# Reordering of the pipeline's fill and drain steps on the scalar, vector and tensor engines

A Trainium2 kernel in raw Bass, reviewed for correctness before it was run.

## The reference

~~~python
import numpy as np
import jax
import jax.numpy as jnp
def _softmax(x, axis=-1):
    return jax.nn.softmax(x, axis=axis)
def _gelu(x):
    return jax.nn.gelu(x, approximate=True)
def _silu(x):
    return jax.nn.silu(x)
def _sigmoid(x):
    return jax.nn.sigmoid(x)
def _layernorm(x, axis=-1, eps=1e-05):
    m = jnp.mean(x, axis=axis, keepdims=True)
    v = jnp.var(x, axis=axis, keepdims=True)
    return (x - m) / jnp.sqrt(v + eps)
def _scatter_add(tgt, idx, src, axis=0):
    return tgt.at[idx].add(src)
def _segment_sum(src, seg, n):
    return jax.ops.segment_sum(src, seg, n)
kernel_name = 'mk_adj_resnorm_d2_adj_r2_e45fdf'
def setup_inputs(seed: int=0):
    np.random.seed(seed)
    _w = jnp.asarray
    def _rec_inputs():
        import jax
        import jax.numpy as jnp
        _gk = jax.random.key(seed)
        x = -0.001547 + 1.001 * jax.random.normal(jax.random.fold_in(_gk, 1), (64, 128, 128), jnp.float32)
        _a = jax.random.bernoulli(jax.random.fold_in(_gk, 2), 0.015625, (64, 128, 128))
        _a = jnp.logical_or(_a, jnp.swapaxes(_a, -1, -2))
        _a = jnp.logical_or(_a, jnp.eye(128, dtype=bool))
        _af = _a.astype(jnp.float32)
        _af = _af * jax.random.uniform(jax.random.fold_in(_gk, 3), (64, 128, 128), jnp.float32, 0.05, 5.99996)
        adj = _af
        return (x, adj)
    x, adj = _rec_inputs()
    def _L0_gnn_setup():
        import jax, jax.numpy as jnp
        import numpy as np
        import math
        CUTOFF = 5.0
        LOG2 = math.log(2.0)
        def ssp(x):
            return jax.nn.softplus(x) - LOG2
        key = jax.random.key(seed)
        ks = jax.random.split(key, 12)
        B, A, C, F, R = (4, 256, 128, 128, 20)
        x = jax.random.normal(ks[0], (B, A, C), dtype=jnp.float32)
        d_ij = jax.random.uniform(ks[1], (B, A, A), dtype=jnp.float32) * 6.0
        widths = jnp.linspace(1.0, CUTOFF, R, dtype=jnp.float32)
        offsets = jnp.zeros((R,), dtype=jnp.float32)
        s = lambda k, shp: jax.random.normal(k, shp, dtype=jnp.float32) * 0.05
        w_in2f = s(ks[2], (C, F))
        fw1, fb1 = (s(ks[3], (R, F)), jnp.zeros((F,), jnp.float32))
        fw2, fb2 = (s(ks[4], (F, F)), jnp.zeros((F,), jnp.float32))
        ow1, ob1 = (s(ks[5], (F, C)), jnp.zeros((C,), jnp.float32))
        ow2, ob2 = (s(ks[6], (C, C)), jnp.zeros((C,), jnp.float32))
        return dict(x=x, d_ij=d_ij, widths=widths, offsets=offsets, w_in2f=w_in2f, fw1=fw1, fb1=fb1, fw2=fw2, fb2=fb2, ow1=ow1, ob1=ob1, ow2=ow2, ob2=ob2)
    _L0_gnn_all = _L0_gnn_setup()
    _L0_gnn_in = {k: v for k, v in _L0_gnn_all.items() if k in ('widths', 'offsets', 'w_in2f', 'fw1', 'fb1', 'fw2', 'fb2', 'ow1', 'ob1', 'ow2', 'ob2')}
    del _L0_gnn_all
    def _L1_gnn_setup():
        import jax, jax.numpy as jnp
        import numpy as np
        B, N, FIN, FOUT = (32, 512, 128, 128)
        NEG_SLOPE = 0.01
        key = jax.random.key(seed)
        k1, k2, k3, k4 = jax.random.split(key, 4)
        node_mat = jax.random.normal(k1, (B, N, FIN), dtype=jnp.float32)
        adj_mat = jax.random.uniform(k2, (B, N, N), dtype=jnp.float32)
        bound = 1.0 / np.sqrt(FIN)
        W = jax.random.uniform(k3, (FOUT, FIN), minval=-bound, maxval=bound, dtype=jnp.float32)
        b = jax.random.uniform(k4, (FOUT,), minval=-bound, maxval=bound, dtype=jnp.float32)
        return {'node_mat': node_mat, 'adj_mat': adj_mat, 'W': W, 'b': b}
    _L1_gnn_all = _L1_gnn_setup()
    _L1_gnn_in = {k: v for k, v in _L1_gnn_all.items() if k in ('W', 'b')}
    del _L1_gnn_all
    return {'x': x, 'adj': adj, 'L0_gnn_widths': _L0_gnn_in['widths'], 'L0_gnn_offsets': _L0_gnn_in['offsets'], 'L0_gnn_w_in2f': _L0_gnn_in['w_in2f'], 'L0_gnn_fw1': _L0_gnn_in['fw1'], 'L0_gnn_fb1': _L0_gnn_in['fb1'], 'L0_gnn_fw2': _L0_gnn_in['fw2'], 'L0_gnn_fb2': _L0_gnn_in['fb2'], 'L0_gnn_ow1': _L0_gnn_in['ow1'], 'L0_gnn_ob1': _L0_gnn_in['ob1'], 'L0_gnn_ow2': _L0_gnn_in['ow2'], 'L0_gnn_ob2': _L0_gnn_in['ob2'], 'L1_gnn_W': _L1_gnn_in['W'], 'L1_gnn_b': _L1_gnn_in['b']}
def reference(x, adj, L0_gnn_widths, L0_gnn_offsets, L0_gnn_w_in2f, L0_gnn_fw1, L0_gnn_fb1, L0_gnn_fw2, L0_gnn_fb2, L0_gnn_ow1, L0_gnn_ob1, L0_gnn_ow2, L0_gnn_ob2, L1_gnn_W, L1_gnn_b):
    import jax
    import jax.numpy as jnp
    def _L0_gnn_ref(x, d_ij, widths, offsets, w_in2f, fw1, fb1, fw2, fb2, ow1, ob1, ow2, ob2):
        import jax, jax.numpy as jnp
        import numpy as np
        import math
        CUTOFF = 5.0
        LOG2 = math.log(2.0)
        def ssp(x):
            return jax.nn.softplus(x) - LOG2
        coeff = -0.5 / (widths * widths)
        diff = d_ij[..., None] - offsets
        f_ij = jnp.exp(coeff * diff * diff)
        rcut = 0.5 * (jnp.cos(d_ij * (math.pi / CUTOFF)) + 1.0) * (d_ij < CUTOFF).astype(d_ij.dtype)
        y = x @ w_in2f
        W = ssp(f_ij @ fw1 + fb1) @ fw2 + fb2
        W = W * rcut[..., None]
        agg = jnp.einsum('bjf,bijf->bif', y, W)
        out = ssp(agg @ ow1 + ob1) @ ow2 + ob2
        return out
    def _L1_gnn_ref(node_mat, adj_mat, W, b):
        import jax, jax.numpy as jnp
        import numpy as np
        B, N, FIN, FOUT = (32, 512, 128, 128)
        NEG_SLOPE = 0.01
        n_neighbors = adj_mat.sum(axis=-1, keepdims=True)
        norm_adj = adj_mat / n_neighbors
        agg = jnp.einsum('bnm,bmf->bnf', norm_adj, node_mat)
        out = jnp.einsum('bnf,of->bno', agg, W) + b
        return jnp.where(out >= 0, out, NEG_SLOPE * out)
    x = _layernorm(x + _L0_gnn_ref(x, adj, L0_gnn_widths, L0_gnn_offsets, L0_gnn_w_in2f, L0_gnn_fw1, L0_gnn_fb1, L0_gnn_fw2, L0_gnn_fb2, L0_gnn_ow1, L0_gnn_ob1, L0_gnn_ow2, L0_gnn_ob2), axis=-1)
    x = _layernorm(x + _L1_gnn_ref(x, adj, L1_gnn_W, L1_gnn_b), axis=-1)
    return x
_drawn_inputs = setup_inputs
def setup_inputs(seed=0):
    import zlib
    import numpy as np
    out = dict(_drawn_inputs(seed))
    spreads = {'L0_gnn_offsets': (0.0, 0.1),
     'L0_gnn_fb1': (0.0, 0.1),
     'L0_gnn_fb2': (0.0, 0.1),
     'L0_gnn_ob1': (0.0, 0.1),
     'L0_gnn_ob2': (0.0, 0.1)}
    factors = {}
    for name, (base, spread) in spreads.items():
        noise = np.random.default_rng([zlib.crc32(name.encode()), seed]).standard_normal(out[name].shape)
        drawn = base * np.exp(spread * noise) if base else spread * noise
        out[name] = jnp.asarray(drawn.astype(out[name].dtype))
    for name, factor in factors.items():
        out[name] = (out[name] * factor).astype(out[name].dtype)
    return out
~~~

## The kernel before

This version passed the check below.

Parts that the change does not touch are left out, as marked.

~~~python
import math
from contextlib import ExitStack
import concourse.bass as bass
from concourse import mybir
F32 = mybir.dt.float32
BF16 = mybir.dt.bfloat16
U32 = mybir.dt.uint32
I32 = mybir.dt.int32
ALU = mybir.AluOpType
ACT = mybir.ActivationFunctionType
AX = mybir.AxisListType
B, N, C, R = 64, 128, 128, 20
PAIRS = B // 2
G = 2
TAB = 34
MAIN = 5
SLOTS = G * (MAIN + 1)
GROUPS, PER = SLOTS // 4, 4
RING = 3
UNROLL = 2 * RING
FIRST = 2 * C + 4 + R
PACKED = FIRST + 4 * C
CUTOFF = 5.0
LN2 = math.log(2.0)
CLAMP = 40.0
EPS = 1e-5
MAGIC = 1.5 * 2.0 ** 23
COS = [(-1.0) ** k * (math.pi / 10) ** (2 * k) / math.factorial(2 * k) for k in range(7)]
GRAPH_OF = [0, 0, 0, 0, 0, 0, 1, 1, 1, 1, 1, 1]
def build(nc, x, xT, adj, adjT, weights, biases, out):
    ctx = ExitStack()
    with ctx:
        def sb(name, shape, dt=F32):
            return ctx.enter_context(nc.sbuf_tensor(name, shape, dt))
        def pb(name, shape):
            return ctx.enter_context(nc.psum_tensor(name, shape, F32))
        def sem(name):
            return ctx.enter_context(nc.semaphore(name))
# ... lines 39 to 67 left out
        ADJ = sb("ADJ", [N, UNROLL, G * N])
        XT = sb("XT", [C, RING, G * N])
        KEY = sb("KEY", [N, G, N])
        KEY2 = sb("KEY2", [N, G, N])
        IDX = sb("IDX", [N, G, 16], U32)
# ... lines 73 to 75 left out
        SEL = sb("SEL", [N, G, N])
# ... lines 77 to 80 left out
        SV = sb("SV", [N, RING, 2, SLOTS])
        RC = sb("RC", [N, RING, SLOTS])
        VB = sb("VB", [N, SLOTS, 32])
# ... lines 84 to 86 left out
        YT = sb("YT", [N, RING, 2 * G, C + TAB])
        M0 = sb("M0", [N, RING, G * N])
        YW0 = sb("YW0", [N, RING, G, C])
        SQ = sb("SQ", [N, GROUPS * N])
        FT = sb("FT", [N, RING, GROUPS * N])
# ... lines 92 to 94 left out
        E = sb("E", [C, PER, GROUPS * N])
        S = sb("S", [C, RING, PER, GROUPS * N])
        P = sb("P", [N, GROUPS, PER * C])
        OH = sb("OH", [N, SLOTS, N])
        AGG = sb("AGG", [C, G * N])
        X = sb("X", [N, RING, G * C])
        XB = sb("XB", [N, RING, G * C])
        HM = sb("HM", [C, G * N])
        L2 = sb("L2", [C, G * N])
        S2 = sb("S2", [C, G * N])
        Z = sb("Z", [N, G * C])
# ... lines 106 to 111 left out
        ADN = sb("ADN", [N, RING, G * N])
# ... lines 113 to 116 left out
        U = sb("U", [N, G * C])
        V = sb("V", [N, G * C])
        Z2 = sb("Z2", [N, G * C])
        OUT = sb("OUT", [N, RING, G * C])
# ... lines 121 to 130 left out
        H = pb("H", [N, PER, 512])
        Wb = [pb(f"Wb{k}", [N, PER * C]) for k in range(2)]
        AG = pb("AG", [N, 512])
        M = pb("M", [N, 512])
        HH = H[:, :, 0:GROUPS * N]
        T1, T2, T3, T4 = (H[:, k, 0:G * N].rearrange("p (g c) -> p g c", g=G) for k in range(4))
        RANK = M[:, 504:506]
        GO = M[:, 0:G * (C + TAB)].rearrange("p (g c) -> p g c", g=G)
        def pair(t):
            return t.rearrange("p (g c) -> p g c", g=G)
        w_dma = sem("w_dma")
# ... lines 142 to 179 left out
        def wait(eng, which, value):
            if not isinstance(value, int) or value > 0:
                eng.wait_ge(which, value)
        block = ctx.enter_context(nc.Block())
        LAG = {"A": 0, "B1": 1, "B2": 2, "C1": 3, "N1": 4, "C2": 4, "N2": 5}
        AHEAD = 2
        def steps(eng, step, lag=LAG["N2"]):
            first = lag + 1
            rolls = (PAIRS - first) // UNROLL
            for t in range(first):
                step(t, t // UNROLL, t % UNROLL)
            with eng.Fori(0, rolls) as q:
                for k in range(UNROLL):
                    c = first + k
                    step(q * UNROLL + c, q + c // UNROLL, c % UNROLL)
            for t in range(first + UNROLL * rolls, PAIRS + lag):
                step(t, t // UNROLL, t % UNROLL)
        def on(t, stage):
            return not isinstance(t, int) or 0 <= t - LAG[stage] < PAIRS
        def w_bank(r, g):
            return (GROUPS * r + g) % 2
        def slot(r, lag=0):
            return (r - lag) % RING
        def turn(cyc, r, lag, ring=RING):
            return cyc * (UNROLL // ring) + (r - lag) // ring, (r - lag) % ring
        def load_a(sp, n, r):
            wait(sp, s["y_mm"], n - 2)
            sp.dma_start(XT[:, slot(r), :], xT[n]).then_inc(loadA[r], 16)
            wait(sp, s["key_ready"], n - 5)
            wait(sp, s["m0_ready"], n - 5)
# ... lines 210 to 219 left out
        def _(sp):
# ... lines 221 to 225 left out
            def step(t, cyc, r):
                def has(lag):
                    return not isinstance(t, int) or 0 <= t - lag < PAIRS
                if has(0) and not (isinstance(t, int) and t == 0):
                    load_a(sp, t, r)
                if has(LAG["B2"]):
                    load_x(sp, t - LAG["B2"], slot(r, LAG["B2"]))
                if has(LAG["C2"]):
                    load_d(sp, t - LAG["C2"], slot(r, LAG["C2"]))
                lag = LAG["N2"] + AHEAD
                if has(lag):
# ... lines 237 to 240 left out
            for r in range(RING):
                sp.wait_ge(stored[r], 16 * ((PAIRS - r + RING - 1) // RING))
            sp.wait_ge(flag_ready, 1)
            general = sp.value_load(flag_i[0:1, 0:1], min_val=0, max_val=1)
            with sp.If(general > 0):
                with sp.Fori(0, PAIRS) as n:
                    sp.dma_start(ADJ[:, 0, :], adjT[n]).then_inc(g_load, 16)
                    sp.dma_start(ADN[:, 0, :], adj[n]).then_inc(g_load, 16)
# ... lines 249 to 255 left out
        POOL_HOT = range(7, 12)
# ... lines 257 to 259 left out
        def _(pool):
# ... lines 261 to 263 left out
            def step(t, cyc, r):
                if on(t, "B2"):
# ... lines 266 to 269 left out
                    wait(pool, s["z_ready"], t - 4)
                    nc.gpsimd.tensor_tensor(pair(XB[:, rr, :]), pair(X[:, rr, :]),
                                            ob2_bc.unsqueeze(1).broadcast_to([N, G, C]), ALU.add).then_inc(s["xb_ready"], 1)
                    for q in POOL_HOT:
# ... lines 274 to 276 left out
                if on(t, "C2"):
                    rr = slot(r, 4)
                    wait(pool, s["v_ready"], t - 3)
                    wait(pool, s["out_ready"], t - 4)
                    nc.gpsimd.tensor_tensor(Z2[:], V[:], X1[:, rr, :], ALU.add).then_inc(s["z2_ready"], 1)
                if on(t, "A"):
                    wait(pool, s["slots_ready"], t + 1)
                    val = SV[:, slot(r), 0, :]
                    nc.gpsimd.tensor_tensor(usq[:], val, val, ALU.mult)
                    nc.gpsimd.tensor_scalar(live[:], val, 0.0, None, ALU.is_gt)
# ... lines 287 to 295 left out
                    nc.gpsimd.drain()
                    nc.gpsimd.tensor_tensor(RC[:, slot(r), :], acc[:], live[:], ALU.mult).then_inc(s["rc_ready"], 1)
                    if isinstance(t, int) and t == 0:
                        pool.wait_ge(v_setup, 1)
                    wait(pool, s["agg_mm"], t - 2)
                    wait(pool, s["y_ready"], t + 1)
                    nc.gpsimd.tensor_tensor(YW0[:, slot(r), :, :], YT[:, slot(r), 0:2 * G:2, 0:C],
                                            W0_bc[:].unsqueeze(1).broadcast_to([N, G, C]), ALU.mult).then_inc(s["yw0_ready"], 1)
                    nc.gpsimd.drain()
            steps(pool, step)
        def act_rstd(act, q, value, k0, k1):
            act.wait_ge(q["mv_ready"], value)
            nc.scalar.activation(lnv[:, k0:k1, :], mv[:, k0:k1, :, 1], ACT.Ln, bias=EPSC)
            nc.scalar.drain()
            nc.scalar.activation(rstd[:, k0:k1, :], lnv[:, k0:k1, :], ACT.Exp, scale=-0.5).then_inc(q["rs_ready"], 1)
        def act_norm(act, q, value, k, src, dst, done):
            act.wait_ge(q["shift_ready"], value)
            for g in range(G):
                last = nc.scalar.activation(dst[:, g * C:(g + 1) * C], src[:, g * C:(g + 1) * C], ACT.Identity,
                                            bias=shift[:, k, g:g + 1], scale=rstd[:, k, g:g + 1])
            last.then_inc(done, 1)
        def act_rowsum(act, q, n, rr):
            wait(act, q["rn_ready"], n)
            for g in range(G):
                last = nc.scalar.activation(scrap[:, g * N:(g + 1) * N], ADN[:, rr, g * N:(g + 1) * N], ACT.Identity, accum_out=ns[:, g:g + 1])
            last.then_inc(q["ns_ready"], 1)
        def act_a2(act, q, n):
            act.wait_ge(q["a2_mm"], n + 1)
            nc.scalar.copy(pair(A2[:]), T3).then_inc(q["a2_ready"], 1)
        @block.scalar
        def _(act):
            nc.scalar.preload_act_table_set("natural_log_exp_and_others")
            act.wait_ge(v_c0, 1)
            def w0_gauss():
                act.wait_ge(v_c1, 1)
                nc.scalar.activation(f0[:, 0:1], noff_c, ACT.Square)
                nc.scalar.drain()
                nc.scalar.activation(f0[:, 1:2], f0[:, 0:1], ACT.Exp, scale=coef_c).then_inc(a_c1, 1)
            def w0_soft():
                act.wait_ge(v_c2, 1)
                nc.scalar.activation(s0[:, 1:2], s0[:, 0:1], ACT.Exp)
                nc.scalar.drain()
                nc.scalar.activation(s0[:, 2:3], s0[:, 1:2], ACT.Ln, bias=0.5, scale=0.5).then_inc(a_c2, 1)
            def step(t, cyc, r):
                n1, n2 = on(t, "N1"), on(t, "N2")
                if on(t, "C1"):
                    act.wait_ge(s["agg_mm"], t - 2)
                    wait(act, s["ow1_mm"], t - 3)
                    nc.scalar.copy(AGG[:], AG[:, 0:G * N]).then_inc(s["agg_ready"], 1)
                if on(t, "A") or on(t, "C1"):
                    wait(act, s["flags_ready"], t)
                if on(t, "A"):
                    c, ra = turn(cyc, r, 0, UNROLL)
                    act.wait_ge(loadA[ra], c * 32 + 32)
                    nc.scalar.activation(negs[:], ADJ[:, ra, :], ACT.Relu, scale=-1.0,
                                         accum_out=news[:, 0:1]).then_inc(s["neg_ready"], 1)
                if on(t, "C2"):
                    c, rr = turn(cyc, r, 4)
                    act.wait_ge(loadD[rr], c * 16 + 16)
                    act_rowsum(act, s, t - 4, rr)
                if on(t, "A"):
                    act.wait_ge(s["y_mm"], t + 1)
                    wait(act, p_ready[2], t - 2)
                    nc.scalar.copy(YT[:, slot(r), 0:2 * G:2, 0:C], pair(M[:, 0:G * C])).then_inc(s["y_ready"], 1)
                if isinstance(t, int) and t == 0:
                    w0_gauss()
                    w0_soft()
                if n1 or n2:
                    act_rstd(act, s, t - 3, 0 if n1 else 1, 2 if n2 else 1)
                if on(t, "B1"):
                    act.wait_ge(s["h_mm"], t)
                    nc.scalar.activation(E[:, 0:2, :], HH[:, 0:2, :], ACT.Exp, bias=FB1)
                    act.wait_ge(s["hb_mm"], t)
                    nc.scalar.activation(E[:, 2:PER, :], HH[:, 2:PER, :], ACT.Exp, bias=FB1).then_inc(s["e_ready"], 1)
                if n1:
                    act_norm(act, s, t - 3, 0, Z, X1[:, slot(r, 4), :], s["x1_ready"])
                if n2:
                    c, rr = turn(cyc, r, 5)
                    if not isinstance(t, int) or t - 5 >= RING:
                        act.wait_ge(stored[rr], c * 16)
                    act_norm(act, s, t - 3, 1, Z2, OUT[:, rr, :], s["out_ready"])
                if on(t, "C1"):
                    act.wait_ge(s["ow1_mm"], t - 2)
                    nc.scalar.activation(pair(L2[:]), T1, ACT.Exp, bias=OB1, accum_out=news[:, 5:6]).then_inc(s["e2_ready"], 1)
                    wait(act, s["ow2_mm"], t - 3)
                    act.wait_ge(s["e2_ready"], t - 2)
                    nc.scalar.activation(S2[:], L2[:], ACT.Ln, bias=0.5, scale=0.5).then_inc(s["s2_ready"], 1)
                if on(t, "A"):
                    act.wait_ge(s["gather_mm"], t + 1)
                    nc.scalar.copy(YT[:, slot(r), 1:2 * G:2, :], GO).then_inc(s["yo_ready"], 1)
                if on(t, "C2"):
                    act_a2(act, s, t - 4)
                if on(t, "B1"):
                    act.wait_ge(s["e_ready"], t)
                    nc.scalar.activation(S[:, slot(r, 1), :, :], E[:], ACT.Ln, bias=0.5, scale=0.5).then_inc(s["s_ready"], 1)
                if on(t, "A"):
                    act.wait_ge(s["slots_ready"], t + 1)
                    wait(act, s["bcast_mm"], t)
                    nc.scalar.copy(VB[:], SV[:, slot(r), 0, :].unsqueeze(2).broadcast_to([N, SLOTS, 32])).then_inc(s["vb_ready"], 1)
                    act.wait_ge(s["bcast_mm"], t + 1)
                    nc.scalar.activation(SQ[:], M[:, 0:GROUPS * N], ACT.Square, bias=noff_c).then_inc(s["sq_ready"], 1)
                    nc.scalar.drain()
                    nc.scalar.activation(FT[:, slot(r), :], SQ[:], ACT.Exp, scale=coef_c).then_inc(s["f_ready"], 1)
            steps(act, step)
            act.wait_ge(flag_ready, 1)
            general = act.value_load(flag_i[0:1, 0:1], min_val=0, max_val=1)
            with act.If(general > 0):
                with act.Fori(0, PAIRS) as n:
                    act.wait_ge(g_load, n * 64 + 64)
                    for g in range(G):
                        act.wait_ge(gs["y_mm"], n * 2 + (g + 1))
                        nc.scalar.copy(YT[:, 0, 0, 0:C], M[:, 0:C]).then_inc(gs["y_ready"], 1)
                        with act.Fori(0, N // PER) as i:
                            m = n * (G * N // PER) + i + g * (N // PER)
                            act.wait_ge(gs["bcast"], m + 1)
                            nc.scalar.activation(SQ[:, 0:N], M[:, 0:N], ACT.Square, bias=noff_c)
                            nc.scalar.drain()
                            nc.scalar.activation(FT[:, 0, 0:N], SQ[:, 0:N], ACT.Exp, scale=coef_c).then_inc(gs["f"], 1)
                            act.wait_ge(gs["hm"], m + 1)
                            nc.scalar.activation(E[:, :, 0:N], E[:, :, 0:N], ACT.Exp)
                            nc.scalar.drain()
                            nc.scalar.activation(E[:, :, 0:N], E[:, :, 0:N], ACT.Ln, bias=0.5, scale=0.5).then_inc(gs["l"], 1)
                    act.wait_ge(gs["hm_ready"], n + 1)
                    nc.scalar.activation(L2[:], HM[:], ACT.Exp)
                    nc.scalar.drain()
                    nc.scalar.activation(L2[:], L2[:], ACT.Ln, bias=0.5, scale=0.5).then_inc(gs["l2_ready"], 1)
                    act_rstd(act, gs, n * 2 + 1, 0, 1)
                    act_norm(act, gs, n * 2 + 1, 0, Z, X1[:, 0, :], gs["x1_ready"])
                    act_rowsum(act, gs, n, 0)
                    act_a2(act, gs, n)
                    act_rstd(act, gs, n * 2 + 2, 1, 2)
                    act_norm(act, gs, n * 2 + 2, 1, Z2, OUT[:, 0, :], gs["out_ready"])
                act.nop()
        def v_residual(v, q, n, rr):
            v.wait_ge(q["ow2_mm"], n + 1)
            v.wait_ge(q["xb_ready"], n + 1)
            nc.vector.tensor_tensor(pair(Z[:]), T2, pair(XB[:, rr, :]), ALU.add).then_inc(q["z_ready"], 1)
        def v_stats(src, k):
            for g in range(G):
# ... lines 435 to 458 left out
        def _(v):
            nc.vector.memset(ones[:], 1.0)
            nc.vector.memset(ones_h[:], 1.0)
            nc.vector.memset(flags[:], 0.0)
            nc.vector.memset(news[:], 0.0)
            nc.vector.memset(YT[:, :, :, C + TAB - 1:C + TAB], 0.0)
            nc.vector.memset(EPSC, EPS)
            v.wait_ge(pool_consts, 2)
# ... lines 467 to 473 left out
            def columns():
# ... lines 475 to 477 left out
                nc.vector.tensor_scalar(FB1L, FB1, LN2, None, ALU.subtract)
                nc.vector.tensor_scalar(OB1L, OB1, LN2, None, ALU.subtract)
                nc.vector.drain()
                nc.vector.reciprocal(coef_c, coef_c)
# ... lines 482 to 486 left out
            def w0_columns():
                v.wait_ge(a_c2, 1)
                nc.vector.scalar_tensor_tensor(s0[:, 3:4], AG[:, 0:1], FB1L, s0[:, 2:3], ALU.add, ALU.max)
                nc.vector.drain()
                nc.vector.tensor_scalar(S2[:, 0:N], ones[:], s0[:, 3:4], None, ALU.mult).then_inc(v_c2, 1)
            def w0_rows():
                v.wait_ge(c_dma, 32)
# ... lines 494 to 513 left out
                nc.vector.drain()
                for t in range(PER):
                    last = nc.vector.tensor_copy(b2_rows[:, t, :], b2_sel[:])
                last.then_inc(v_setup, 1)
            def times_y(t, r, rr, g):
                v.wait_ge(w_mm[g], t - 1)
                wait(v, scat_mm[g], t - 2)
                y = YT[:, rr, :, 0:C]
                if g != 1:
                    y = YT[:, rr, g, 0:C].unsqueeze(1).broadcast_to([N, PER, C])
                nc.vector.tensor_tensor(P[:, g, :].rearrange("p (t c) -> p t c", t=PER),
                                        Wb[w_bank(r, g)][:].rearrange("p (t c) -> p t c", t=PER), y, ALU.mult).then_inc(p_ready[g], 1)
            def hot(rr, q):
                last = one_hot(nc.vector, q, SV[:, rr, 1, q:q + 1], RC[:, rr, q:q + 1])
                if q % PER == PER - 1 or q + 1 in POOL_HOT:
                    last.then_inc(oh_ready[q // PER], 1)
            def step(t, cyc, r):
                a, b2, c1, n1, c2, n2 = (on(t, k) for k in ("A", "B2", "C1", "N1", "C2", "N2"))
                ra, rb = slot(r), slot(r, 2)
                tab = YT[:, ra, 0:2 * G:2, C:C + TAB]
                ovt = YT[:, ra, 1:2 * G:2, C:C + TAB]
                c, rd = turn(cyc, r, 0, UNROLL)
                if a:
                    v.wait_ge(loadA[rd], c * 32 + 32)
                    nc.vector.scalar_tensor_tensor(KEY[:], pair(ADJ[:, rd, :]), CUTOFF, pair(ADJ[:, rd, :]),
                                                   ALU.is_lt, ALU.mult).then_inc(s["key_ready"], 1)
                if n1:
                    v.wait_ge(s["z_ready"], t - 3)
                    last = v_stats(Z, 0)
                if n2:
                    v.wait_ge(s["z2_ready"], t - 4)
                    last = v_stats(Z2, 1)
                if n1 or n2:
                    last.then_inc(s["st_ready"], 1)
                if a:
                    v.wait_ge(s["key_ready"], t + 1)
                    wait(v, s["agg_mm"], t - 2)
# ... lines 551 to 553 left out
                    last.then_inc(s["top8_ready"], 1)
                if isinstance(t, int) and t == 0:
                    columns()
                if b2:
# ... lines 558 to 567 left out
                if a:
# ... lines 569 to 571 left out
                    for g in range(G):
                        nc.vector.max_index(IDX[:, g, 0:8], tab[:, g, 0:8], KEY[:, g, :])
                if isinstance(t, int) and t == 0:
                    w0_hidden()
                if n1:
# ... lines 577 to 581 left out
                if b2:
                    if a:
                        v.wait_ge(s["key2_ready"], t + 1)
                    hot(rb, 2)
                elif a:
                    nc.vector.drain()
                if a:
                    for g in range(G):
                        last = nc.vector.max(tab[:, g, 8:16], KEY2[:, g, :])
                    last.then_inc(s["top16_ready"], 1)
                if b2:
                    hot(rb, 3)
                    times_y(t, r, rb, 0)
                if a:
                    v.wait_ge(s["top16_ready"], t + 1)
                    nc.vector.tensor_scalar(over[:], tab[:, :, MAIN:16], 0.0, None, ALU.is_gt).then_inc(s["over_ready"], 1)
                if n1 or n2:
                    v_shift(v, s, t - 3, 0 if n1 else 1, 2 if n2 else 1)
                if a:
                    v.wait_ge(s["over_ready"], t + 1)
                    with nc.allow_low_precision(reason="whole numbers up to 11"):
                        nc.vector.tensor_reduce(cnt[:, ra, :], over[:], AX.X, ALU.add).then_inc(s["cnt_ready"], 1)
                if isinstance(t, int) and t == 1:
                    w0_rows()
                if a:
                    for g in range(G):
                        last = nc.vector.max_index(IDX[:, g, 8:16], tab[:, g, 8:16], KEY2[:, g, :])
                    last.then_inc(s["idx_ready"], 1)
                    nc.vector.tensor_copy(news[:, 1:3], tab[:, :, 15])
                if b2:
                    times_y(t, r, rb, 1)
                if a:
                    v.wait_ge(s["idx_ready"], t + 1)
                    nc.vector.tensor_copy(tab[:, :, 16:32], IDX[:])
                    v.wait_ge(s["rank_mm"], t + 1)
                    nc.vector.tensor_copy(tab[:, :, 32], RANK).then_inc(s["rank_ready"], 1)
                if b2:
# ... lines 619 to 628 left out
                if a:
                    v.wait_ge(s["sela_ready"], t + 1)
                    wait(v, s["gather_mm"], t)
                    for g in range(G):
                        last = nc.vector.scalar_tensor_tensor(SEL[:, g, :], iota[:], end[:, g:g + 1], SELa[:, g, :],
                                                              ALU.is_lt, ALU.mult)
                    last.then_inc(s["sel_ready"], 1)
                    nc.vector.tensor_scalar(news[:, 3:5], end[:], float(N), None, ALU.subtract).then_inc(s["news_ready"], 1)
                if isinstance(t, int) and t == 0:
                    w0_columns()
                if isinstance(t, int) and t == 1:
                    bias_rows()
                if b2:
                    hot(rb, 6)
                    times_y(t, r, rb, 2)
                if a:
                    v.wait_ge(s["yo_ready"], t + 1)
                    nc.vector.tensor_scalar(rel[:], ovt[:, :, 32], part5[:, 0:1], -1.0, ALU.subtract, ALU.mult).then_inc(s["rel_ready"], 1)
                    for g, q in ((0, 0), (1, 8)):
# ... lines 648 to 651 left out
                if a:
                    v.wait_ge(s["rel_ready"], t + 1)
                    nc.vector.tensor_tensor(mask[:], iota[:, 0:16].unsqueeze(1).broadcast_to([N, G, 16]),
                                            rel[:].unsqueeze(2).broadcast_to([N, G, 16]), ALU.is_equal).then_inc(s["mask_ready"], 1)
                if a or c1:
                    if a:
                        v.wait_ge(s["news_ready"], t + 1)
                        v.wait_ge(s["neg_ready"], t + 1)
                    if c1:
                        v.wait_ge(s["e2_ready"], t - 2)
                    nc.vector.tensor_tensor(flags[:, 0:6], flags[:, 0:6], news[:, 0:6], ALU.max).then_inc(s["flags_ready"], 1)
                if c2:
                    v_rn(v, s, t - 4)
                if a:
                    v.wait_ge(s["mask_ready"], t + 1)
                    nc.vector.tensor_tensor(picked[:], ovt[:, :, 0:32].rearrange("p g (k c) -> p g k c", k=2),
                                            mask[:].unsqueeze(2).broadcast_to([N, G, 2, 16]), ALU.mult).then_inc(s["picked_ready"], 1)
                if a:
                    v.wait_ge(s["picked_ready"], t + 1)
                    nc.vector.tensor_reduce(SV[:, ra, :, 5:8:2].rearrange("p k g -> p g k"), picked[:],
                                            AX.X, ALU.add).then_inc(s["slots_ready"], 1)
                if c1:
                    v_residual(v, s, t - 3, slot(r, 3))
                if c2:
                    v_scale(v, s, t - 4)
                    wait(v, s["z2_ready"], t - 4)
                    v_leaky(v, s, t - 4)
            steps(v, step)
            nc.vector.drain()
            nc.vector.tensor_scalar(flags[:, 5:6], flags[:, 5:6], math.exp(CLAMP), None, ALU.subtract)
            nc.vector.drain()
            nc.vector.tensor_reduce(flag1[:], flags[:], AX.X, ALU.max)
            nc.vector.drain()
            nc.vector.tensor_scalar(flag2[:], flag1[:], 0.0, None, ALU.is_gt).then_inc(flag_v, 1)
            v.wait_ge(flag_pe, 1)
            nc.vector.tensor_scalar(flag_i[:], M[0:1, 0:1], 0.0, None, ALU.is_gt).then_inc(flag_ready, 1)
            v.wait_ge(flag_ready, 1)
            general = v.value_load(flag_i[0:1, 0:1], min_val=0, max_val=1)
            with v.If(general > 0):
                with v.Fori(0, PAIRS) as n:
                    v.wait_ge(g_load, n * 64 + 64)
                    nc.vector.tensor_scalar(g_k[:], ADJ[:, 0, :], 0.1, MAGIC, ALU.mult, ALU.add)
# ... lines 694 to 710 left out
                    nc.vector.memset(AGG[:], 0.0)
                    nc.vector.tensor_tensor(pair(XB[:, 0, :]), pair(X[:, 0, :]),
                                            ob2_bc.unsqueeze(1).broadcast_to([N, G, C]), ALU.add).then_inc(gs["xb_ready"], 1)
                    nc.vector.drain()
                    for g in range(G):
                        with v.Fori(0, N // PER) as i:
# ... lines 717 to 731 left out
                            nc.vector.tensor_tensor(P[:, 0, :].rearrange("p (t c) -> p t c", t=PER),
                                                    Wb[0][:].rearrange("p (t c) -> p t c", t=PER),
                                                    YT[:, 0, 0, 0:C].unsqueeze(1).broadcast_to([N, PER, C]), ALU.mult)
                            nc.vector.drain().then_inc(gs["p"], 1)
                            v.wait_ge(gs["scat"], m + 1)
                            nc.vector.tensor_tensor(AGG[:, g * N:(g + 1) * N], AG[:, 0:N], AGG[:, g * N:(g + 1) * N], ALU.add)
                            nc.vector.drain()
                    nc.vector.drain().then_inc(gs["agg"], 1)
                    v.wait_ge(gs["ow1_mm"], n + 1)
                    nc.vector.tensor_scalar(pair(HM[:]), T1, OB1, CLAMP, ALU.add, ALU.min).then_inc(gs["hm_ready"], 1)
                    v.wait_ge(gs["l2_ready"], n + 1)
                    nc.vector.scalar_tensor_tensor(pair(S2[:]), T1, OB1L, pair(L2[:]), ALU.add, ALU.max).then_inc(gs["s2_ready"], 1)
                    v_residual(v, gs, n, 0)
                    nc.vector.drain()
                    v_stats(Z, 0)
# ... lines 747 to 762 left out
        def pe_ow1(pe, q, n):
            for g in range(G):
                last = mm(T1[:, g, :], ow1s, AGG[:, g * N:(g + 1) * N])
            last.then_inc(q["ow1_mm"], 1)
        def pe_ow2(pe, q, n):
            pe.wait_ge(q["s2_ready"], n + 1)
            for g in range(G):
                last = mm(T2[:, g, :], S2[:, g * N:(g + 1) * N], ow2s)
            last.then_inc(q["ow2_mm"], 1)
        def pe_agg2(pe, q, n, rr, ra):
            pe.wait_ge(q["x1_ready"], n + 1)
            for g in range(G):
                last = mm(T3[:, g, :], X1[:, rr, g * C:(g + 1) * C], ADJ[:, ra, g * N:(g + 1) * N])
# ... lines 776 to 787 left out
        def _(pe):
            pe.wait_ge(v_c0, 1)
            pe.wait_ge(w_dma, 16)
            def w0_out():
                pe.wait_ge(v_c2, 2)
                pe.wait_ge(c_dma, 32)
                mm(AG[:, 0:C], S2[:, 0:N], fw2s).then_inc(pe_c2, 1)
            def hidden(rr, i0, i1):
                for i in range(i0, i1):
# ... lines 797 to 805 left out
            def scatter(t, rr, g):
                pe.wait_ge(p_ready[g], t - 1)
                if PER * g not in POOL_HOT:
                    pe.wait_ge(oh_ready[g], t - 1)
                if PER * g + PER - 1 in POOL_HOT:
# ... lines 811 to 815 left out
                        zeros(t, rr, 0)
                    last = mm(AG[:, h * N:(h + 1) * N], P[:, g, i * C:(i + 1) * C], OH[:, q, :],
                              start=(q in (0, MAIN + 1)), stop=False)
                last.then_inc(scat_mm[g], 1)
            def zeros(t, rr, h):
                return mm(AG[:, h * N:(h + 1) * N], YW0[:, rr, h, :], M0[:, rr, h * N:(h + 1) * N], start=False)
            def rank(t, r):
                pe.wait_ge(s["cnt_ready"], t + 1)
                pe.wait_ge(s["y_ready"], t + 1)
                mm(RANK, upper[:], cnt[:, slot(r), :]).then_inc(s["rank_mm"], 1)
            def gather(t, r):
                pe.wait_ge(s["sel_ready"], t + 1)
                pe.wait_ge(s["rank_ready"], t + 1)
                for g in range(G):
                    last = mm(GO[:, g, :], SEL[:, g, :], YT[:, slot(r), 2 * g, :])
                last.then_inc(s["gather_mm"], 1)
            def step(t, cyc, r):
                early = isinstance(t, int) and t < 2
                r1, r2, r4 = slot(r, 1), slot(r, 2), slot(r, 4)
                if isinstance(t, int) and t == 2:
                    pe.wait_ge(v_setup, 2)
                if on(t, "B2"):
                    w_group(t, r, r2, 0)
                if on(t, "A"):
                    c, ra = turn(cyc, r, 0, UNROLL)
                    pe.wait_ge(loadA[ra], c * 32 + 32)
                    wait(pe, s["sq_ready"], t)
                    for g in range(G):
                        last = mm(M[:, g * C:(g + 1) * C], XT[:, slot(r), g * N:(g + 1) * N], win)
                    last.then_inc(s["y_mm"], 1)
                wait(pe, s["z_ready"], min(t - 3, PAIRS) if isinstance(t, int) else t - 3)
                wait(pe, s["u_ready"], t - 4)
                if early:
                    if t == 0:
                        pe.wait_ge(a_c1, 1)
                        mm(AG[:, 0:1], fw1s[0:R, :], f0[0:R, 1:2]).then_inc(pe_c1, 1)
                    rank(t, r)
# ... lines 853 to 858 left out
                if on(t, "B2"):
                    w_group(t, r, r2, 1)
                if early:
                    if t == 1:
                        gather(t, r)
                if on(t, "B1"):
                    hidden(r1, 2, PER).then_inc(s["hb_mm"], 1)
                if on(t, "B2"):
                    wait(pe, s["agg_ready"], t - 2)
                    scatter(t, r2, 0)
                if on(t, "A") and not early:
                    rank(t, r)
                if on(t, "B2"):
                    w_group(t, r, r2, 2)
                if on(t, "B1") and (on(t, "C1") or on(t, "C2")):
                    pe.wait_ge(s["e_ready"], t)
                if on(t, "C1"):
                    pe.wait_ge(s["agg_ready"], t - 2)
                    pe_ow1(pe, s, t - 3)
                if on(t, "C2"):
                    pe_agg2(pe, s, t - 4, r4, turn(cyc, r, 4, UNROLL)[1])
                if on(t, "A") and not early:
                    gather(t, r)
                if on(t, "B2"):
                    pe.wait_ge(s["yw0_ready"], t - 1)
                    pe.wait_ge(s["m0_ready"], t - 1)
                    scatter(t, r2, 1)
                if on(t, "C1"):
                    pe_ow2(pe, s, t - 3)
                if on(t, "C2"):
                    pe_out(pe, s, t - 4)
                if on(t, "B2"):
                    scatter(t, r2, 2)
                if on(t, "A"):
                    pe.wait_ge(s["yo_ready"], t + 1)
                    pe.wait_ge(s["vb_ready"], t + 1)
                    for g in range(GROUPS):
                        src = VB[:, PER * g:PER * g + PER, :].rearrange("p t r -> p (t r)")
                        last = nc.tensor.transpose(M[:, g * N:(g + 1) * N], src, ident[:])
                    last.then_inc(s["bcast_mm"], 1)
                if on(t, "B2"):
                    zeros(t, r2, 1).then_inc(s["agg_mm"], 1)
            steps(pe, step)
            pe.wait_ge(flag_v, 1)
            mm(M[0:1, 0:1], flag2[:], ones[:, 0:1]).then_inc(flag_pe, 1)
            pe.wait_ge(flag_ready, 1)
            general = pe.value_load(flag_i[0:1, 0:1], min_val=0, max_val=1)
            with pe.If(general > 0):
                with pe.Fori(0, PAIRS) as n:
                    pe.wait_ge(g_load, n * 64 + 64)
                    for g in range(G):
# ... lines 910 to 926 left out
                    pe_ow1(pe, gs, n)
                    pe_ow2(pe, gs, n)
                    pe_agg2(pe, gs, n, 0, 0)
                    pe_out(pe, gs, n)
                pe.nop()
def kernel(**inputs):
# ... lines 933 to 936 left out
    def pairs(a):
        return a.reshape(PAIRS, G, N, N).transpose(0, 2, 1, 3).reshape(PAIRS, N, G * N)
    def col(a):
        return a.reshape(-1, 1)
# ... lines 941 to 957 left out
    for name, a in layouts.items():
        a = _np.ascontiguousarray(a)
        arrays[f"in_{name}"] = a
        args.append(nc.dram_tensor(f"in_{name}", a.shape, _mybir.dt.from_np(a.dtype), kind="ExternalInput").ap())
    args.append(nc.dram_tensor("result", (PAIRS, N, G * C), _mybir.dt.float32, kind="ExternalOutput").ap())
    build(nc, *args)
    r = _run(nc, [arrays], core_ids=[0])
    got = r.results[0]["result"]
    return _np.ascontiguousarray(got.reshape(PAIRS, N, G, C).transpose(0, 2, 1, 3).reshape(B, N, C))
~~~

## The change

The software pipeline runs 32 pairs through staged steps, and its first few and last few steps are only partly full. In the second step (t = 1) the scalar engine now copies the gathered overflow rows as soon as the gather lands, between the two halves of the hidden-layer exponential. In the last step that holds stage C1, the softplus, the second output matmul and the residual add of the final pair move ahead of the other stages' work, so that its normalisation starts sooner. Steady-state steps keep their order.

~~~diff
--- before.py
+++ after.py
@@ -335,16 +335,29 @@
                 act.wait_ge(v_c2, 1)
                 nc.scalar.activation(s0[:, 1:2], s0[:, 0:1], ACT.Exp)
                 nc.scalar.drain()
                 nc.scalar.activation(s0[:, 2:3], s0[:, 1:2], ACT.Ln, bias=0.5, scale=0.5).then_inc(a_c2, 1)
+            def soft(t):
+                act.wait_ge(s["ow1_mm"], t - 2)
+                nc.scalar.activation(pair(L2[:]), T1, ACT.Exp, bias=OB1, accum_out=news[:, 5:6]).then_inc(s["e2_ready"], 1)
+                wait(act, s["ow2_mm"], t - 3)
+                act.wait_ge(s["e2_ready"], t - 2)
+                nc.scalar.activation(S2[:], L2[:], ACT.Ln, bias=0.5, scale=0.5).then_inc(s["s2_ready"], 1)
+            def overflow_rows(t, r):
+                act.wait_ge(s["gather_mm"], t + 1)
+                nc.scalar.copy(YT[:, slot(r), 1:2 * G:2, :], GO).then_inc(s["yo_ready"], 1)
             def step(t, cyc, r):
                 n1, n2 = on(t, "N1"), on(t, "N2")
+                early = isinstance(t, int) and t < 2
+                late = isinstance(t, int) and t > PAIRS + 1
                 if on(t, "C1"):
                     act.wait_ge(s["agg_mm"], t - 2)
                     wait(act, s["ow1_mm"], t - 3)
                     nc.scalar.copy(AGG[:], AG[:, 0:G * N]).then_inc(s["agg_ready"], 1)
                 if on(t, "A") or on(t, "C1"):
                     wait(act, s["flags_ready"], t)
+                if on(t, "C1") and late:
+                    soft(t)
                 if on(t, "A"):
                     c, ra = turn(cyc, r, 0, UNROLL)
                     act.wait_ge(loadA[ra], c * 32 + 32)
                     nc.scalar.activation(negs[:], ADJ[:, ra, :], ACT.Relu, scale=-1.0,
@@ -359,13 +372,16 @@
                     nc.scalar.copy(YT[:, slot(r), 0:2 * G:2, 0:C], pair(M[:, 0:G * C])).then_inc(s["y_ready"], 1)
                 if isinstance(t, int) and t == 0:
                     w0_gauss()
                     w0_soft()
+                    overflow_rows(t, r)
                 if n1 or n2:
                     act_rstd(act, s, t - 3, 0 if n1 else 1, 2 if n2 else 1)
                 if on(t, "B1"):
                     act.wait_ge(s["h_mm"], t)
                     nc.scalar.activation(E[:, 0:2, :], HH[:, 0:2, :], ACT.Exp, bias=FB1)
+                    if early:
+                        overflow_rows(t, r)
                     act.wait_ge(s["hb_mm"], t)
                     nc.scalar.activation(E[:, 2:PER, :], HH[:, 2:PER, :], ACT.Exp, bias=FB1).then_inc(s["e_ready"], 1)
                 if n1:
                     act_norm(act, s, t - 3, 0, Z, X1[:, slot(r, 4), :], s["x1_ready"])
@@ -373,17 +389,12 @@
                     c, rr = turn(cyc, r, 5)
                     if not isinstance(t, int) or t - 5 >= RING:
                         act.wait_ge(stored[rr], c * 16)
                     act_norm(act, s, t - 3, 1, Z2, OUT[:, rr, :], s["out_ready"])
-                if on(t, "C1"):
-                    act.wait_ge(s["ow1_mm"], t - 2)
-                    nc.scalar.activation(pair(L2[:]), T1, ACT.Exp, bias=OB1, accum_out=news[:, 5:6]).then_inc(s["e2_ready"], 1)
-                    wait(act, s["ow2_mm"], t - 3)
-                    act.wait_ge(s["e2_ready"], t - 2)
-                    nc.scalar.activation(S2[:], L2[:], ACT.Ln, bias=0.5, scale=0.5).then_inc(s["s2_ready"], 1)
-                if on(t, "A"):
-                    act.wait_ge(s["gather_mm"], t + 1)
-                    nc.scalar.copy(YT[:, slot(r), 1:2 * G:2, :], GO).then_inc(s["yo_ready"], 1)
+                if on(t, "C1") and not late:
+                    soft(t)
+                if on(t, "A") and not early:
+                    overflow_rows(t, r)
                 if on(t, "C2"):
                     act_a2(act, s, t - 4)
                 if on(t, "B1"):
                     act.wait_ge(s["e_ready"], t)
@@ -528,8 +539,9 @@
                 if q % PER == PER - 1 or q + 1 in POOL_HOT:
                     last.then_inc(oh_ready[q // PER], 1)
             def step(t, cyc, r):
                 a, b2, c1, n1, c2, n2 = (on(t, k) for k in ("A", "B2", "C1", "N1", "C2", "N2"))
+                late = isinstance(t, int) and t > PAIRS + 1
                 ra, rb = slot(r), slot(r, 2)
                 tab = YT[:, ra, 0:2 * G:2, C:C + TAB]
                 ovt = YT[:, ra, 1:2 * G:2, C:C + TAB]
                 c, rd = turn(cyc, r, 0, UNROLL)
@@ -596,8 +608,11 @@
                     v.wait_ge(s["top16_ready"], t + 1)
                     nc.vector.tensor_scalar(over[:], tab[:, :, MAIN:16], 0.0, None, ALU.is_gt).then_inc(s["over_ready"], 1)
                 if n1 or n2:
                     v_shift(v, s, t - 3, 0 if n1 else 1, 2 if n2 else 1)
+                if c1 and late:
+                    wait(v, s["x1_ready"], t - 3)
+                    v_residual(v, s, t - 3, slot(r, 3))
                 if a:
                     v.wait_ge(s["over_ready"], t + 1)
                     with nc.allow_low_precision(reason="whole numbers up to 11"):
                         nc.vector.tensor_reduce(cnt[:, ra, :], over[:], AX.X, ALU.add).then_inc(s["cnt_ready"], 1)
@@ -669,9 +684,9 @@
                 if a:
                     v.wait_ge(s["picked_ready"], t + 1)
                     nc.vector.tensor_reduce(SV[:, ra, :, 5:8:2].rearrange("p k g -> p g k"), picked[:],
                                             AX.X, ALU.add).then_inc(s["slots_ready"], 1)
-                if c1:
+                if c1 and not late:
                     v_residual(v, s, t - 3, slot(r, 3))
                 if c2:
                     v_scale(v, s, t - 4)
                     wait(v, s["z2_ready"], t - 4)
@@ -830,8 +845,9 @@
                     last = mm(GO[:, g, :], SEL[:, g, :], YT[:, slot(r), 2 * g, :])
                 last.then_inc(s["gather_mm"], 1)
             def step(t, cyc, r):
                 early = isinstance(t, int) and t < 2
+                late = isinstance(t, int) and t > PAIRS + 1
                 r1, r2, r4 = slot(r, 1), slot(r, 2), slot(r, 4)
                 if isinstance(t, int) and t == 2:
                     pe.wait_ge(v_setup, 2)
                 if on(t, "B2"):
@@ -874,17 +890,19 @@
                     pe.wait_ge(s["e_ready"], t)
                 if on(t, "C1"):
                     pe.wait_ge(s["agg_ready"], t - 2)
                     pe_ow1(pe, s, t - 3)
+                    if late:
+                        pe_ow2(pe, s, t - 3)
                 if on(t, "C2"):
                     pe_agg2(pe, s, t - 4, r4, turn(cyc, r, 4, UNROLL)[1])
                 if on(t, "A") and not early:
                     gather(t, r)
                 if on(t, "B2"):
                     pe.wait_ge(s["yw0_ready"], t - 1)
                     pe.wait_ge(s["m0_ready"], t - 1)
                     scatter(t, r2, 1)
-                if on(t, "C1"):
+                if on(t, "C1") and not late:
                     pe_ow2(pe, s, t - 3)
                 if on(t, "C2"):
                     pe_out(pe, s, t - 4)
                 if on(t, "B2"):
~~~

## The check

The check is the build for the chip, then a run in the instruction-level simulator with its race detector on. The run must end, and the outputs must be finite and agree with the reference within bounds. The ways it can end:

A. it passes
B. a data race: two accesses to the same memory (SBUF, PSUM or DRAM) that nothing orders, a PSUM bank conflict among them
C. a semaphore race: a wait that different increments can meet, or an increment or clear that is not ordered with a wait and can change what the wait sees
D. deadlock or hang: instructions wait on each other for ever, whether the build finds the cycle, the simulator stops, or the run times out
E. NaN or inf turns up in an output or on the way
F. wrong values: finite, but they differ from the reference by more than the check allows
G. a read of memory that was never written or still holds another tile's data, or an access out of bounds
H. the build refuses the kernel: no space, an operand or instruction that the hardware rules do not allow, or a check of the builder such as low-precision accumulation
I. the chip stops the program with an error

## The review, before the run

**Which steps change.** `PAIRS` is 32. `steps` runs t = 0..5 statically, t = 6..29 in the `Fori`, and t = 30..36 statically. `early` is t = 0 and 1. `late` is t ≥ 34, and C1 covers t = 3..34, so the late path with C1 is t = 34 alone, for pair 31. In the rolled loop t is not an int, so both flags are false.

**Each moved action happens once per step.**
- `overflow_rows` runs at t = 0 after `w0_soft()`, at t = 1 inside B1, and from t = 2 in the old place. B1 is off at t = 0, so nothing runs twice.
- `soft`, `pe_ow2` and `v_residual` are split by `late` / `not late`. `e2_ready`, `s2_ready`, `ow2_mm` and `z_ready` all still end at 32.

**Fill, t = 0.** Nothing on ACT lay between `w0_soft()` and the old copy, so the order is the same.

**Fill, t = 1.** PE issues the gather before `hidden(r1, 2, PER).then_inc(s["hb_mm"], 1)`. ACT's old wait on `hb_mm` already implied `gather_mm` ≥ 2, so the earlier wait cannot close a new cycle.
- The copy reads M while PE may write H banks 2 and 3, so there is no bank conflict.
- The second exponential still carries `e_ready`, after both halves.
- `vb_ready` still follows both exponentials on ACT. PE waits for it before the broadcast transposes, so H is free before step 2 rewrites it.

**Drain, t = 34, progress.**
- ACT copies AGG (`agg_mm` ≥ 32), waits `flags_ready` ≥ 34, and enters `soft`.
- `soft` needs `ow1_mm` ≥ 32. PE reaches that with `z_ready` ≥ 31, `u_ready` ≥ 30 and `agg_ready` ≥ 32, all supplied by step 33 or by that AGG copy.
- ACT's `ow2_mm` ≥ 31 comes from step 33. `s2_ready` then reaches 32 and PE's early `pe_ow2` proceeds.
- ACT continues to row sums, rstd and norm. The vector statistics and `v_shift` precede the residual, so `x1_ready` reaches 31.
- The vector engine passes `wait(v, s["x1_ready"], t - 3)` (31), then `ow2_mm` ≥ 32 and `xb_ready` ≥ 32. PE's `pe_agg2` needs only `x1_ready` ≥ 31. There is no cycle.

**Z, the place that deserves the least trust.** Z has one buffer. `act_norm` for pair 30 reads it on ACT while the residual of pair 31 overwrites it. Formerly the vector engine's `e2_ready` wait covered this, because `soft` followed the norm on ACT. At t = 34 `soft` precedes the norm, so that cover is gone. The new `x1_ready` ≥ 31 wait replaces it, and its increment sits on the second of the two norm activations. The statistics of pair 30 read Z earlier on the same engine, and the `nc.vector.drain()` after them comes before the residual.

**Other reused buffers at t = 34.**
- `news[:, 5:6]`: `soft` stays after the `flags_ready` ≥ 34 wait, so the previous flags read is done. The next read waits `e2_ready` ≥ 32.
- S2: rewritten only after `ow2_mm` ≥ 31. L2: PE waited `s2_ready` ≥ 31 in step 33, before the matmul whose `ow1_mm` ≥ 32 `soft` waits for, and the `e2_ready` wait stands between Exp and Ln.
- T1 and T2 (H banks 0 and 1): PE waited `z_ready` ≥ 31. The earlier T1 read is covered by step 33's `s2_ready` wait. The early residual reads bank 1 while PE may fill banks 2 and 3.
- Z2: pool still waits `out_ready` directly. `shift`: step 35's rewrite follows that step's rstd on ACT, which comes after the last norm.
- `v_rn` followed directly by `v_scale` already occurs at t = 35 in the passing version, where C1 is off, so losing the residual between them is not a new situation.

**After t = 34.** ACT no longer waits on flags, since A and C1 are both off. PE's `min(t - 3, PAIRS)` asks for 32, which is met.

**Shapes, slots, numerics.** Operands are unchanged. `slot(r, 3)` with r = 4 is 1, which is 31 mod 3. No arithmetic changes and nothing new is allocated.

Chances: A 93%, B 3%, C 0.5%, D 2%, E 0.3%, F 0.6%, G 0.2%, H 0.3%, I 0.1%.

Forecast: A

## The result

The version passed the check.

## An earlier try

An earlier version of this change failed with a data race:

~~~text
RaceCondition: Single-core race (core 0)
READ(Z) without proper synchronization with prior op WRITE(Z) which is DVE instruction #1777, but this READ is only synchronized with DVE instructions through #1776.
Prior Instruction I-3196 : DVE TensorTensor wait:S[xb_ready]>=32 out=[dt.float32@Z_set:[[256, 128], [1, 256]]] in=[dt.float32@H_set+512:[[2048, 128], [1, 256]], dt.float32@XB_set+256:[[768, 128], [1, 256]]] op=AluOpType.add  update:S[z_ready]++1
Current Instruction I-1701 : ACT Activation wait:S[shift_ready]>=31 out=[dt.float32@X1_set:[[768, 128], [1, 128]]] in=[dt.float32@Z_set:[[256, 128], [1, 128]], dt.float32@shift_set:[[4, 128], [1, 1]], dt.float32@rstd_set:[[4, 128], [1, 1]], 0] func=ActivationFunctionType.Identity 
~~~

From that version to this one:

~~~diff
--- before.py
+++ after.py
@@ -604,18 +604,19 @@
                 if b2:
                     hot(rb, 3)
                     times_y(t, r, rb, 0)
                 if a:
                     v.wait_ge(s["top16_ready"], t + 1)
                     nc.vector.tensor_scalar(over[:], tab[:, :, MAIN:16], 0.0, None, ALU.is_gt).then_inc(s["over_ready"], 1)
                 if n1 or n2:
                     v_shift(v, s, t - 3, 0 if n1 else 1, 2 if n2 else 1)
                 if c1 and late:
+                    wait(v, s["x1_ready"], t - 3)
                     v_residual(v, s, t - 3, slot(r, 3))
                 if a:
                     v.wait_ge(s["over_ready"], t + 1)
                     with nc.allow_low_precision(reason="whole numbers up to 11"):
                         nc.vector.tensor_reduce(cnt[:, ra, :], over[:], AX.X, ALU.add).then_inc(s["cnt_ready"], 1)
                 if isinstance(t, int) and t == 1:
                     w0_rows()
                 if a:
                     for g in range(G):
~~~

## Which parts matter

Each of these was run through the same check:

- the change without its part at lines 368 to 385 (from `act.wait_ge(s["hb_mm"], t)`) of the kernel before: failed with a data race ("RaceCondition: Single-core race (core 0) / WRITE(YT) without proper synchronization with prior op WRITE(YT) which is Activation instruction #7, but this WRITE is only synchronized with Activation instructions through #5. / Prior Instruction I-1042 : ACT TensorCopy wait:S[gather_mm]>=1 out=[dt.float32@YT_set+162:[[1944, 128], [324, 2], [1, 162]]] in=[dt.float32@M_set:[[512, 128], [1, 324]]]  update:S[yo_ready]++1")

## Why

The change only moves work. Each move had to leave every action running exactly once, and had to keep or replace any ordering that came from the old position. C1 covers t = 3..34, so the late path with C1 is t = 34, pair 31. The early path is t = 0 and 1.

**Z.** Z has one buffer. At t = 34 the vector engine writes pair 31 into it, while `act_norm(act, s, t - 3, 0, Z, X1[:, slot(r, 4), :], s["x1_ready"])` on the scalar engine reads pair 30.
- In the old order, `soft`'s work came after that norm on the scalar engine. The vector engine's `v.wait_ge(s["e2_ready"], t - 2)` came before the residual, so it also proved that the norm was done.
- With `soft` moved ahead of the norm and the residual ahead of that wait, the proof is gone. `wait(v, s["x1_ready"], t - 3)` replaces it with 31. `last.then_inc(done, 1)` sits on the second of the two norm activations, so both reads are over.
- The earlier try lacked that line and failed on this pair. Its write waits `xb_ready` >= 32, which is pair 31. Its read waits `shift_ready` >= 31 and is ordered only through DVE instruction #1776, one before the write.

The place of the wait matters too. In vector order `v_shift` comes first, then the `x1_ready` wait. In scalar order the wait on `shift_ready` in `act_norm` comes before the `x1_ready` increment. Had the vector wait stood above `v_shift`, it would have waited for a norm that itself waits for the shift. Not run.

**Once per step.** The scalar engine's copy of GO is split over three places: t = 0 after `w0_soft()`, t = 1 inside B1, and `if on(t, "A") and not early` for the rest.
- The run without the part from line 368 keeps the new call at t = 0 and also the old copy. Both wait for `gather_mm` >= 1 and write the same rows of YT.
- The tool reported an unordered WRITE(YT) after the TensorCopy waiting for `gather_mm` >= 1. The second instruction is not printed; the code makes the duplicate copy the natural reading.
- The same version would also run the softplus twice at t = 34, but the check stopped earlier.

**Copy at t = 1.** PE's `gather(t, r)` precedes `hidden(r1, 2, PER).then_inc(s["hb_mm"], 1)`. The scalar engine already had to wait for `hb_mm` before its old copy, so waiting for `gather_mm` a little sooner asks for nothing new. The copy reads M while PE fills H banks 2 and 3.

**`news` and flags.** `soft` writes `news[:, 5:6]`. It stands after `wait(act, s["flags_ready"], t)`, which is 34 there and follows the flags read of step 33. By the code that read is also covered a second way: `soft` waits for `ow1_mm` >= 32, PE issues that matmul after its wait on `z_ready` >= 31, and the residual of step 33 that gives this count follows the flags read in vector order. So the place below the flags wait is not shown to be needed. Not run.

**PE at t = 34.** `pe_ow2` directly follows `pe_ow1` and waits for `s2_ready` >= 32. The scalar engine reaches that increment without needing anything later from PE: `ow1_mm` is 32 by then and `ow2_mm` is 31 from step 33. T2's previous reader is covered by PE's wait on `z_ready` >= 31.

**Not settled.** No run isolates the t = 1 placement, the place of `soft` after the flags wait, or the PE move. No timing is printed, so whether the reordering helps is not run. The review's argument for `shift` rests partly on lines that are left out.

## On a chip

All the runs shown are in the simulator, so agreement on a chip and any gain in time are open; nothing shown covers either. The PSUM page says that two engines on one bank and quadrant at once raise an error and can give wrong data; the code separates the moved accesses by bank or semaphore, and that was judged here by reading and by the simulator, not on a chip.

## The review in hindsight

The review was right, and the deciding step was its paragraph on Z. It said that `soft` now precedes the norm, "so that cover is gone", that "The new `x1_ready` ≥ 31 wait replaces it", and that the increment sits on the second activation. The earlier try confirms it: without that wait the detector named the same read and the same write, with semaphore values that fit the same pairs.

Its check that each moved action happens once per step also proved to be the right question. The run with a part left out fits a copy that was done twice at t = 0.

It closed the progress question by walking the scalar engine up to the `x1_ready` increment and noting that `v_shift` precedes the residual, which is what keeps the new wait from being a cycle.

At least one line leans on code that is not printed: that the rewrite of `shift` in step 35 follows that step's rstd. That is plausible and the pass agrees with it, but the review could not have read it. No real flaw.

## What to carry to other kernels

When work moves earlier on one engine, list the waits on other engines that its semaphore satisfied, and ask which older accesses were ordered only because they stood before it. Here a softplus semaphore had been guarding the single buffer Z, and the move needed another wait to prove the norm done; this version uses a direct wait on the reader's own semaphore. Add that wait after everything the reader itself needs from the waiting engine. When a call is split over boundary steps, check that the conditions partition the steps, since the version with an old copy left in place beside the new one failed with a write-write race.
